# A change to a kernel

A Trainium2 kernel in Tile. Each change is traced through the code before it is run; then its result is given, and at the end why.

## The inputs

From the reference program:

~~~python
kernel_name = 'mk_adj_preln_d4_adj_512_9f3484'
~~~

The reference program's inputs, by name, type and shape:

~~~text
x: float32 [3327, 512]
adj: int32 [3327, 3327]
L0_gnn_W: float32 [8, 512, 64]
L0_gnn_a1: float32 [8, 64]
L0_gnn_a2: float32 [8, 64]
L1_gnn_W: float32 [512, 512]
L1_gnn_a_l: float32 [4, 128]
L1_gnn_a_r: float32 [4, 128]
L2_gnn_W: float32 [512, 512]
L2_gnn_a: float32 [1, 8, 128]
L3_gnn_W_self: float32 [512, 512]
L3_gnn_b_self: float32 [512]
L3_gnn_W_nb: float32 [512, 512]
L3_gnn_b_nb: float32 [512]
L3_gnn_W_comb: float32 [1024, 512]
L3_gnn_b_comb: float32 [512]
~~~

## The kernel

This version passes the check below. Parts that the changes do not touch are left out, as marked.

~~~python
from contextlib import ExitStack
import concourse.bass as bass
import concourse.tile as tile
from concourse import mybir
from concourse.masks import make_identity
from concourse._compat import with_exitstack
F32 = mybir.dt.float32
BF16 = mybir.dt.bfloat16
I32 = mybir.dt.int32
U32 = mybir.dt.uint32
FP8 = mybir.dt.float8e4
F32R = mybir.dt.float32r
# ... lines 13 to 17 left out
P = 128
# ... lines 19 to 21 left out
BIG = 2.0 ** 30
S2_MAX = 30.0
S_CLIP = 40.0
GP_ON_DVE = [(5, 12, 19), tuple(range(18, 26)), (4, 9, 14, 19, 24)]
KIND = "bssvv"
@with_exitstack
def tile_gnn(ctx: ExitStack, tc: tile.TileContext, x, adj, W0, a01, W1, al, ar, W2, a2,
             Ws, bs, Wn, bn, Wc, bc, out):
    nc = tc.nc
    N, D = x.shape
    NT = (N + P - 1) // P
    KC = D // P
    main = ctx.enter_context(ExitStack())
    def pn(t):
        return min(P, N - t * P)
    PER = 4
    chunks = [(t, min(PER, NT - t)) for t in range(0, NT, PER)]
    where = {t0 + k: (c, k) for c, (t0, n) in enumerate(chunks) for k in range(n)}
    JG = [(0, 6), (6, 6), (12, 6), (18, 4), (22, 4)]
    JM = max(n for _, n in JG)
    jwhere = {j0 + i: (g, i) for g, (j0, n) in enumerate(JG) for i in range(n)}
    heads = [8, 4, 8]
    WMAX = PER * P
    const = main.enter_context(tc.tile_pool(name="const", bufs=1))
    dram = main.enter_context(tc.tile_pool(name="scratch", bufs=1, space=DRAM))
    ps = main.enter_context(tc.tile_pool(name="ps", bufs=2, space=PSUM))
# ... lines 48 to 61 left out
    bias = const.tile([P, D], F32, name="bias")
# ... lines 63 to 68 left out
    maskd = [[dram.tile([P, nt, nj, P], FP8, name=f"mask_{c}_{g}") for g, (_, nj) in enumerate(JG)]
             for c, (_, nt) in enumerate(chunks)]
    s1d = [dram.tile([NT, H, P], F32, name=f"s1_{l}") for l, H in enumerate(heads)]
    def dims(l):
        H = heads[l]
        DA = D // H + 1
        AO = -(-(3 * DA + 1) // 8) * 8 if l != 1 else 3 * DA + 1
        return H, DA, AO, 2 * AO
    abd = []
    for l in range(3):
        H, DA, AO, HW = dims(l)
        if l == 1:
            abd.append([dram.tile([H, 2, P, nj, AO], BF16, name=f"ab{l}_{g}") if KIND[g] == "b" else
                        dram.tile([H, 2, P, nj, 2 * DA], F32, name=f"ab{l}_{g}") for g, (_, nj) in enumerate(JG)])
        else:
            abd.append([dram.tile([H, P, nj, HW], BF16, name=f"ab{l}_{g}") for g, (_, nj) in enumerate(JG)])
# ... lines 85 to 87 left out
    def x_rows(l, t):
        if l == 0:
            return x[t * P:t * P + pn(t), :]
        c, k = where[t]
        return xs[l][c][k * P:k * P + pn(t), :]
    mk = main.enter_context(tc.tile_pool(name="mk", bufs=6))
    work = main.enter_context(ExitStack())
    pre = work.enter_context(tc.tile_pool(name="pre", bufs=2))
    def transposed(src, pool, name, bufs=2, behind=None):
        tp = ps.tile([P, KC, P], F32, name="tp", bufs=2)
        for k in range(KC):
            tr = nc.tensor.transpose(tp[:, k, :], src[:, k * P:(k + 1) * P], ident)
            if k == 0 and behind:
                after(tr, behind)
        dst = pool.tile([P, KC, P], F32, name=name, bufs=bufs)
        copied.append(nc.scalar.copy(dst, tp).ins.name)
        return dst
    def after(inst, name):
        tc.add_manual_dep(inst.ins, name, mybir.DependencyInfo(mybir.DependencyClass.NoSync,
                                                               mybir.DependencyReason.SCHED_ONLY))
    stored = {}
    gone = []
    stats = []
    copied = []
    WW = D // 2 + 8
    def load_comb(i):
        wc = pre.tile([P, KC, 2 * WW], F32, name="w")
        wc = wc[:, :, :D]
        ld = nc.sync.dma_start(wc, Wc[i * D:(i + 1) * D, :].rearrange("(c p) o -> p c o", p=P))
        after(ld, stored["gate"])
        return wc
    class Fusion:
# ... lines 120 to 122 left out
        def load(self, k, behind):
            self.w[k] = pre.tile([P, D], F32, name="xt")
            after(nc.gpsimd.dma_start(self.w[k], self.w_src[k * P:(k + 1) * P, :]), behind)
        def block(self, k, behind):
            w = self.w.pop(k)
            wT = transposed(w, pre, "hT", 2, behind)
            pw = ps.tile([P, D], F32, name="mm")
            for m in range(KC):
                nc.tensor.matmul(pw, wT[:, m, :], self.wc[:, m, :], start=(m == 0), stop=(m == KC - 1))
            nc.scalar.copy(w, pw)
            nc.gpsimd.dma_start(Xd[self.i][k * P:(k + 1) * P, :], w)
        def load_biases(self):
            if self.i == 0:
                after(nc.gpsimd.dma_start(bias, bc.partition_broadcast(P)), stored["gate"])
            self.b = pre.tile([P, KC], F32, name="bv", bufs=1)
            with nc.allow_non_contiguous_dma(reason="512 values"):
                after(nc.gpsimd.dma_start(self.b, self.b_src.rearrange("(c p) -> p c", p=P)), stored["gate"])
        def biases(self, behind):
            pb = ps.tile([P, D], F32, name="mm")
            for m in range(KC):
                mm = nc.tensor.matmul(pb, self.b[:, m:m + 1].to_broadcast([P, P]), self.wc[:, m, :],
                                      start=(m == 0), stop=(m == KC - 1))
                if m == 0:
                    after(mm, behind)
            nc.vector.tensor_add(bias, bias, pb)
    def load_mask(pool, t, g):
        hooks.done += 1
        n = pn(t)
        c, k = where[t]
        j0, nj = JG[g]
        w = min(nj * P, N - j0 * P)
        at = pool.tile([P, JM * P], BF16, name="at", bufs=3)
        if n < P:
            nc.vector.memset(at, 0.0)
        elif w < nj * P:
            nc.vector.memset(at[:, w:nj * P], 0.0)
        ld = nc.gpsimd.dma_start(at[:n, :w], adj[t * P:t * P + n, j0 * P:j0 * P + w])
        if gone:
            after(ld, gone[-2] if len(gone) > 1 else stored[NT - 1])
        tp = ps.tile([P, 8, P], BF16, name="tp", bufs=2)
        for j in range(nj):
# ... lines 164 to 185 stand in the diff
                        loops.append((v[:, k, t0 + k - j0, :].bitcast(U32), dg1[:, t0 + k, :].bitcast(U32)))
            tiles.append(v)
        if self_loops != "later":
            set_loops(loops)
        return (tiles, loops) if self_loops == "later" else tiles
    def set_loops(loops, behind=None):
        for to, d in loops:
            cp = nc.gpsimd.tensor_copy(to, d)
            if behind:
                after(cp, behind)
    class Layer:
        pass
    DH = D // 8
    a_srcs = [a01, (al, ar), (a2[0, :, :DH], a2[0, :, DH:])]
    def open_layer(l):
        L = Layer()
        L.l = l
        L.to_store = []
        if l == 3:
            L.w = []
            for i in range(2):
                w = pre.tile([P, KC, 2 * WW], F32, name="w")[:, :, :D]
                after(nc.sync.dma_start(w, Xd[i].rearrange("(c p) o -> p c o", p=P)), stored["gate"])
                L.w.append(w)
            return L
        H = heads[l]
        DK = D // H
        H2 = H // 2
        w = pre.tile([P, KC, 2 * WW], F32, name="w")[:, :, :2 * (D // 2 + H)]
        L.w = w.rearrange("p c (f o) -> p c f o", f=2)
# ... lines 216 to 229 stand in the diff
                    ld = nc.sync.dma_start(dst, W[k * P:(k + 1) * P, f * (D // 2):(f + 1) * (D // 2)])
                    if l:
                        after(ld, stored["gate"])
        def fold(i, k):
            pr = pre.tile([P, 2, H2, DK], F32, name="e" if l or i else "AB", bufs=1)
            m = (nc.gpsimd if l == 0 and i else nc.vector).tensor_mul(
                pr, L.w[:, k, :, :D // 2].rearrange("p f (g o) -> p f g o", g=H2), av[i])
# ... lines 237 to 248 stand in the diff
        nc.vector.memset(L.s12, 0.0)
        return L
    def norm(xt, pool, behind=None):
        st = pre.tile([P, 6], F32, name="st", bufs=4)
        bn = nc.vector.bn_stats(st, xt)
        if behind:
            after(bn, behind)
        mv = pre.tile([P, 4], F32, name="mv", bufs=4)
        stats.append(nc.vector.bn_aggr(mv[:, 0:2], st).ins.name)
        nc.gpsimd.tensor_scalar(mv[:, 2:3], mv[:, 1:2], EPS, None, op0=ALU.add)
        nc.gpsimd.tensor_tensor(mv[:, 2:3], mv[:, 2:3], neghalf, ALU.pow)
        nc.gpsimd.tensor_scalar(mv[:, 3:4], mv[:, 0:1], mv[:, 2:3], -1.0, op0=ALU.mult, op1=ALU.mult)
        return mv
    def normed(xt, mv, pool, behind=None):
        h = pool.tile([P, D], F32, name="h", bufs=2)
        act = nc.scalar.activation(h, xt, AF.Relu, bias=mv[:, 3:4], scale=mv[:, 2:3])
        if behind:
            after(act, behind)
        return h
    def high(v):
# ... lines 269 to 271 left out
    def pieces(L, t, AB, pool, first, behind=None):
        l = L.l
        g, jj = jwhere[t]
        H, DA, AO, HW = dims(l)
        o, two = (t % 2, 2) if first else (0, 1)
        if o == 0:
            L.pt = pool.tile([P, H, 2, two, AO] if l == 1 else [P, H, two, HW], BF16, name="pt", bufs=3 if first else 2)
        pt = L.pt
        nc.gpsimd.memset(pt[:, :, :, o, 3 * DA:AO] if l == 1 else
                         pt[:, :, o].rearrange("p h (a w) -> p h a w", a=2)[..., 3 * DA:AO], 1.0)
        def dst(s, a):
            if l == 1:
                return pt[:, :, a, o, s * DA:(s + 1) * DA]
            return pt[:, :, o, a * AO + s * DA:a * AO + (s + 1) * DA]
        r = pool.tile([P, 2, H, DA], F32, name="r", bufs=2 if first else 1)
        sb = nc.vector.tensor_sub(r, AB, high(AB))
        if behind:
            after(sb, behind)
        for a in range(2):
            cp = nc.scalar.copy(dst(0, a), high(AB[:, a]))
            if behind:
                after(cp, behind)
        for a in range(2):
            nc.gpsimd.tensor_sub(dst(2, a), r[:, a], high(r[:, a]))
        for a in range(2):
            nc.scalar.copy(dst(1, a), high(r[:, a]))
        js = slice(jj + 1 - two, jj + 1)
        if o == two - 1 and l == 1:
# ... lines 300 to 305 stand in the diff
    def projected(L, t, hT, first):
        l, n = L.l, pn(t)
        H, DA, AO, HW = dims(l)
        H2 = H // 2
# ... lines 310 to 317 stand in the diff
            pws.append(pw)
        return pws
    def scaled(L, t, pws, pool, first, behind=None):
        H, DA, AO, HW = dims(L.l)
        DK, H2 = DA - 1, H // 2
        s2 = L.s12[:, 1, t, :]
        AB = pool.tile([P, 2, H, DA], F32, name="AB", bufs=2 if first else 1)
        ex = nc.scalar.activation(AB[:, 0, :, DK], s2, AF.Exp)
        if behind:
            after(ex, behind)
        nc.scalar.activation(AB[:, 1, :, DK], s2, AF.Exp, scale=SLOPE)
        for f in range(2):
            hs = slice(f * H2, (f + 1) * H2)
            nc.vector.tensor_mul(AB[:, :, hs, :DK],
                                 pws[f][:, None, :D // 2].rearrange("p a (h d) -> p a h d", h=H2).to_broadcast([P, 2, H2, DK]),
                                 AB[:, :, hs, DK:DA].to_broadcast([P, 2, H2, DK]))
        return AB
    def parts(L, t, AB, pool, first, behind=None):
        l = L.l
        g, jj = jwhere[t]
        H, DA, AO, HW = dims(l)
        H2 = H // 2
        if l == 1 and KIND[g] != "b":
            for f in range(2):
                hs = slice(f * H2, (f + 1) * H2)
                pt = pool.tile([P, H2, 2, 2, DA], F32R, name="pt", bufs=2)
                v = pt.rearrange("p h a s d -> p s a h d")
                cp = nc.scalar.copy(v[:, 0], AB[:, :, hs])
                if behind:
                    after(cp, behind)
                nc.vector.tensor_sub(v[:, 1], AB[:, :, hs], v[:, 0].bitcast(F32))
                L.to_store.append((abd[l][g][hs, :, :, jj, :].rearrange("h a p w -> p h a w"),
                                   pt.rearrange("p h a s d -> p h a (s d)").bitcast(F32)))
        else:
            pieces(L, t, AB, pool, first, behind)
        if t == JG[g][0] + JG[g][1] - 1:
            js = slice(JG[g][0], t + 1)
            nc.vector.tensor_scalar(L.ks2[:, js], L.s12[:, 1, js, :], BIG, None, op0=ALU.mult)
            nc.vector.tensor_scalar(L.ns2[:, js], L.s12[:, 1, js, :], -1.0, None, op0=ALU.mult)
    def project_last(L, t, hT, i, behind=None):
        n = pn(t)
        c, kk = where[t]
        g, jj = jwhere[t]
        pw = ps.tile([P, D], F32, name="mm")
        for k in range(KC):
            mm = nc.tensor.matmul(pw, hT[:, k, :], L.w[i][:, k, :], start=(k == 0), stop=(k == KC - 1))
            if k == 0 and behind:
                after(mm, behind)
        L.mm = mm.ins.name
        if i == 0:
            def add():
                y = pre.tile([P, D], F32, name="AB", bufs=1)
                sm = nc.vector.tensor_add(y, pw, bias)
                if behind:
                    after(sm, stats[-chunks[-1][1]])
# ... lines 373 to 376 left out
        else:
            pt = pre.tile([P, 2, D], F32R, name="pt")
            nc.scalar.copy(pt[:, 0], pw)
            nc.vector.tensor_sub(pt[:, 1], pw, pt[:, 0].bitcast(F32))
            nc.sync.dma_start(y2d[g][:, jj], pt.bitcast(F32))
    def send_s1(L, t, pool, first):
        c, k = where[t]
        t0, nt = chunks[c]
        if k + 1 < nt:
            return
        H = heads[L.l]
        tps = ps.tile([PER * H, P], F32, name="mm" if first else "tp", bufs=2)
# ... lines 389 to 392 left out
    def node_stages(L, t, get_x, pool, first=False):
# ... lines 394 to 414 left out
        if first:
            return [lambda: (q.update(x=get_x()), statistics(), relu()), turn,
                    lambda: parts(L, t, scaled(L, t, projected(L, t, q["hT"], first), pool, first), pool, first), send]
        stages = [lambda: q.update(x=get_x()), statistics, relu, turn]
        if L.l == 3:
            return stages + [lambda: project_last(L, t, q["hT"], 1), own]
        return stages + [lambda: q.update(pw=projected(L, t, q["hT"], first)),
                         lambda: q.update(AB=scaled(L, t, q["pw"], pool, first, behind())),
                         lambda: parts(L, t, q["AB"], pool, first, behind()), send]
    def close_terms(L):
        l = L.l
        H = heads[l]
        s2v = L.s12[:, 1].rearrange("p t h -> p h t")
        ex = pre.tile([P, 2 * H], F32, name="ex", bufs=1)
        nc.vector.tensor_reduce(ex[:, :H], s2v, AX.X, ALU.max)
        nc.vector.tensor_reduce(ex[:, H:], s2v, AX.X, ALU.min)
        nc.vector.tensor_scalar(ex[:, H:], ex[:, H:], -1.0, None, op0=ALU.mult)
        tp = ps.tile([2 * H, P], F32, name="tp", bufs=2)
        nc.tensor.transpose(tp, ex, ident)
        m = pre.tile([16, 1], F32, name="mx", bufs=1)
        nc.vector.tensor_reduce(m[:2 * H], tp, AX.X, ALU.max)
        dgm = pre.tile([16, 16], F32, name="dgm", bufs=1)
        nc.vector.tensor_scalar(dgm[:2 * H, :2 * H], ident[:2 * H, :2 * H], m[:2 * H], None, op0=ALU.mult)
        pM = ps.tile([P, 2 * H], F32, name="mm")
        nc.tensor.matmul(pM, ones_row[:2 * H, :], dgm[:2 * H, :2 * H], start=True, stop=True)
        M = pre.tile([P, 2 * H], F32, name="M", bufs=1)
        nc.vector.tensor_copy(M, pM)
        fl = pre.tile([1, 1], F32, name="fl", bufs=1)
        nc.vector.tensor_reduce(fl, M[0:1, :], AX.X, ALU.max)
        nc.vector.tensor_scalar(fl, fl, S2_MAX, None, op0=ALU.is_gt)
        nc.vector.tensor_max(flagf, flagf, fl)
        L.c = pre.tile([P, NT, 2, H], F32, name="cpm")
        Mb = M[:, None, :H].to_broadcast([P, NT, H])
        s1v = L.s12[:, 0]
        uv = pre.tile([P, D], F32, name="e", bufs=1)
        u, v = [uv[:, o:o + NT * H].rearrange("p (t h) -> p t h", h=H) for o in (0, D // 2)]
        nc.vector.tensor_scalar(u, Mb, SLOPE, None, op0=ALU.mult)
        nc.vector.tensor_scalar(v, s1v, 1.0 - SLOPE, None, op0=ALU.mult)
        nc.vector.tensor_sub(L.c[:, :, 0, :], v, u)
        nc.vector.scalar_tensor_tensor(L.c[:, :, 0, :], Mb, -1.0, L.c[:, :, 0, :], op0=ALU.mult, op1=ALU.min)
        nc.vector.tensor_add(v, v, Mb)
        nc.vector.tensor_max(v, v, u)
        nc.vector.tensor_scalar(L.c[:, :, 1, :], v, -1.0, None, op0=ALU.mult)
        nc.scalar.activation(L.c, L.c, AF.Exp)
    class Hooks:
        def __init__(self):
            self.masks, self.tiles, self.flying, self.small, self.done = [], [], [], [], 0
        def run(self, every, n, masks=1, steps=1):
            for st in list(self.flying):
                for _ in range(min(steps, len(st))):
                    st.pop(0)()
                if not st:
                    self.flying.remove(st)
            if self.small:
                self.small.pop(0)()
            if self.tiles and n % every == 0:
                st = self.tiles.pop(0)
                st.pop(0)()
                self.flying.append(st)
            for _ in range(masks):
                if self.masks:
                    self.masks.pop(0)()
        def drain(self):
            while self.tiles or self.flying:
                self.run(1, 0, 0)
    def real(a, g, ks, th):
        nj = JG[g][1]
        k0, k1 = ks[0], ks[-1] + 1
        t = mp.tile([P, 2, nj, P], F32R, name="ts" if KIND[g] == "s" else "tv", bufs=3 if KIND[g] == "s" else 2)
# ... lines 484 to 502 stand in the diff
            for h in range(H):
                if last and h == H - 1:
                    for k in range(nt):
                        x_last[t0 + k] = load_x(l, t0 + k, mp, "A", A_BUFS[l], behind=gone[-1])
                    fusion = close()
                    if fusion:
# ... lines 509 to 516 stand in the diff
                    for g, (_, nj) in enumerate(JG):
                        if l == 1:
                            tl = mp.tile([P, JM * 2 * DA], F32R, name="ab", bufs=7)
                            two = KIND[g] != "b"
                            w = 2 * DA if two else AO
# ... lines 522 to 557 stand in the diff
                deg = l == 0 and h == 0
                for a in range(2 if l == 1 else 1):
                    passes = [(range(k0, min(nt, k0 + 2)), range(NT)) for k0 in range(0, nt, 2)]
                    if c == 0 and h == 0 and a == 0:
                        cut = JG[-1][0]
                        passes = [(ks, range(0, cut)) for ks, _ in passes] + [(ks, range(cut, NT)) for ks, _ in passes]
                    acc = {}
                    for ks, js in passes:
                        thr = {}
                        for j in js:
                            g, jj = jwhere[j]
                            if l == 1 and KIND[g] != "b" and g not in thr:
                                thr[g] = real(a, g, ks, th)
                            for k in ks:
                                if j == 0:
                                    acc[k] = accs.tile([P, 512], F32, name="acc")
                                if g in thr:
                                    mm = nc.tensor.matmul(acc[k][:, :2 * DA], thr[g][:, k - ks[0], jj, :], ab[a][g][:, jj, :],
                                                     start=(j == 0), stop=(j == NT - 1), skip_group_check=True)
                                elif l == 1:
                                    mm = nc.tensor.matmul(acc[k][:, :3 * DA], th[a][g][:, k, jj, :], ab[a][g][:, jj, :3 * DA],
                                                     start=(j == 0), stop=(j == NT - 1), skip_group_check=True)
                                else:
                                    o = 1 if deg else 0
                                    nc.tensor.matmul(acc[k][:, :3 * DA + o], th[0][g][:, k, jj, :],
                                                     ab[0][g][:, jj, :3 * DA + o], start=(j == 0), stop=False,
                                                     skip_group_check=True)
                                    mm = nc.tensor.matmul(acc[k][:, AO:AO + 3 * DA + o], th[1][g][:, k, jj, :],
                                                     ab[0][g][:, jj, AO:AO + 3 * DA + o], start=False, stop=(j == NT - 1),
                                                     skip_group_check=True)
                            if j == JG[3][0]:
                                late = mm.ins.name
                        if l == 2 and last and h == H - 1:
                            load_y2(yp, 0, late)
                        if js[-1] != NT - 1:
                            continue
                        for k in ks:
# ... lines 595 to 600 left out
                            if deg:
                                n = pn(t0 + k)
                                nc.vector.tensor_reduce(deg2[:n, t0 + k:t0 + k + 1],
                                                        acc[k][:n, 3 * DA:AO + 3 * DA + 1:AO], AX.X, ALU.add)
                        gone.append(mm.ins.name)
                        hooks.run(1 if last else 3, hook, 2 if hook % 2 and c == 0 or hook % 3 == 0 and c else 1, 2 if last else 1)
                        hook += 1
                    if a == 0:
                        for pu, mu in flip:
                            nc.vector.tensor_tensor(pu, pu, mu, ALU.bitwise_xor)
                        if h == H - 1 and not last:
                            pending = loops
                if h == H - 1 and not last:
                    set_loops(pending, gone[-2])
# ... lines 615 to 617 left out
                nc.vector.tensor_mul(Rv, Rv, L.c[:, t0:t0 + nt, :, h:h + 1].to_broadcast([P, nt, 2, DA]))
                num = R[:, :, 0, :]
                nc.vector.tensor_add(num[:, :nt], Rv[:, :, 0, :], Rv[:, :, 1, :])
                rc = mp.tile([P, PER, 1], F32, name="rc")
                nc.vector.tensor_scalar(rc[:, :nt], num[:, :nt, DK:DA], S_MIN, None, op0=ALU.max)
                nc.vector.reciprocal(rc[:, :nt], rc[:, :nt])
                for k in range(nt):
                    nc.vector.tensor_scalar(A[k][:, h * DK:(h + 1) * DK], num[:, k, :DK], rc[:, k], None, op0=ALU.mult)
                if deg:
                    dv = slice(t0, t0 + nt)
                    nc.vector.tensor_scalar(rdeg2[:, dv], deg2[:, dv], 2.0, None, op0=ALU.max)
                    nc.vector.reciprocal(rdeg2[:, dv], rdeg2[:, dv])
                if h == H - 2 and not last:
                    while l == 0 and hooks.done < (t0 + nt + chunks[c + 1][1]) * len(JG):
                        hooks.masks.pop(0)()
                    nmasks, loops = mask_tiles(c + 1, "later") if l == 1 else (mask_tiles(c + 1), [])
            masks = nmasks
            hooks.tiles += [node_stages(N_, t0 + k, lambda t=t0 + k, a=A[k]: finish(l, t, a), pre) for k in range(nt)]
        hooks.run(1, 0, 0)
        fusion = close()
        if fusion:
            for k in range(2):
                fusion.block(k, gone[-1])
            fusion.biases(gone[-1])
        adds = run_left()
        hooks.drain()
        for add in adds:
            add()
        if fusion:
            for k in range(2, KC):
                fusion.load(k, gone[-1])
                fusion.block(k, gone[-1])
        for add in run_left():
            add()
    y2 = []
    def load_y2(pool, g, name=None):
        tl = pool.tile([P, JG[g][1], 2, D], F32R, name=f"y2_{g}", bufs=1)
        ld = nc.gpsimd.dma_start(tl.bitcast(F32), y2d[g])
        if name:
            tc.add_manual_dep(ld.ins, name, mybir.DependencyInfo(mybir.DependencyClass.Sync,
                                                                 mybir.DependencyReason.DATA))
        y2.append(tl)
    x_last = {}
    def load_x(l, t, pool, *name, behind=None):
        n = pn(t)
        xt = pool.tile([P, D], F32, name=name[0], bufs=name[1])
        if n < P:
            st = (nc.gpsimd if behind else nc.vector).memset(xt, 0.0)
# ... lines 666 to 673 stand in the diff
        xt = x_last.pop(t) if t in x_last else load_x(l, t, pre, "xt", 2)
        e = pre.tile([P, D], F32, name="e", bufs=1)
        nc.scalar.activation(e, a, AF.Relu, scale=-1.0)
        nc.scalar.activation(e, e, AF.Exp, scale=-1.0)
        nc.vector.scalar_tensor_tensor(e, e, -1.0, a, op0=ALU.add, op1=ALU.max)
        nc.gpsimd.tensor_add(xt, xt, e)
        nc.gpsimd.dma_start(x_rows(l + 1, t), xt[:n])
        return xt
    hooks = Hooks()
    def lay_out(pool, *tags):
        for name, n, dt, bufs in tags:
            pool.tile([P, n], dt, name=name, bufs=bufs)
    left = []
    def run_left():
        adds = [project() for project in left]
        left.clear()
        return adds
    rp = work.enter_context(tc.tile_pool(name="rows", bufs=1))
    lay_out(rp, ("s1b", WMAX, F32, 2))
    masking = ExitStack()
    bp = masking.enter_context(tc.tile_pool(name="pieces", bufs=1))
    lay_out(bp, ("ab", JM * 400, BF16, 7))
    ip = masking.enter_context(tc.tile_pool(name="masks", bufs=1))
    with tc.tile_pool(name="first", bufs=1) as fp:
        lay_out(fp, ("pt", 16 * 400, BF16, 3), ("AB", 1040, F32, 2), ("r", 1040, F32, 2), ("hT", D, F32, 2))
        xa = []
        def first_x(t, lead=6):
            while len(xa) < min(NT, t + lead):
                u = len(xa)
# ... lines 703 to 728 stand in the diff
            yp = main.enter_context(tc.tile_pool(name="early", bufs=1, side="right", reuse_waits="tile"))
        mp = att.enter_context(tc.tile_pool(name=f"att{l}", bufs=1, reuse_waits="tile"))
        lay_out(mp, *tags[l])
        nxt = []
        def open_next():
            nxt.extend([open_layer(l + 1), Fusion(l, load_comb(l)) if l < 2 else None])
            return nxt[0]
        def close():
            return nxt[1]
        attention(L, hooks, open_next, close)
        att.close()
        if l == 0:
            masking.close()
        L = nxt[0]
    dm = const.tile([P, 1], F32, name="dm")
    nc.vector.tensor_reduce(dm, deg2, AX.X, ALU.min)
    dt = ps.tile([1, P], F32, name="tp", bufs=2)
    nc.tensor.transpose(dt, dm, ident)
    dr = const.tile([1, 1], F32, name="dr")
    nc.vector.tensor_reduce(dr, dt, AX.X, ALU.min)
    nc.vector.tensor_scalar(dr, dr, 1.0, None, op0=ALU.is_lt)
    nc.vector.tensor_max(flagf, flagf, dr)
    work.close()
    with tc.tile_pool(name="agg", bufs=1, reuse_waits="tile") as op:
        y2n = [(f"y2_{g}", nj * 2 * D, F32R, 1) for g, (_, nj) in enumerate(JG)]
        lay_out(op, ("y1", D, F32, 3), ("xo", D, F32, 3), ("o", D, F32, 3), y2n[4], ("gap", 40 * 1024, FP8, 1),
                y2n[3], ("mf", JM * P, F32R, 6), y2n[1], y2n[2])
        rows = {}
        def own_rows(t):
            n = pn(t)
# ... lines 759 to 761 left out
            xt = op.tile([P, D], F32, name="xo", bufs=3)
            nc.sync.dma_start(xt[:n], x_rows(3, t))
            rows[t] = y1, xt
        m0 = mask_tiles(0)
        for g in range(1, len(JG)):
# ... lines 767 to 769 left out
        for c, (t0, nt) in enumerate(chunks):
            masks = m0 if c == 0 else mask_tiles(c)
            kss = [range(nt)] if c == 0 else [[k] for k in range(nt)]
            for ks in kss:
                acc = {k: accs.tile([P, 512], F32, name="acc") for k in ks}
                for g, (j0, nj) in enumerate(JG):
                    for k in ks:
                        mf = op.tile([P, JM, P], F32R, name="mf", bufs=6)
                        if g % 2:
                            nc.vector.tensor_copy(mf[:, :nj], masks[g][:, k])
                        else:
                            nc.scalar.copy(mf[:, :nj], masks[g][:, k])
                        for jj in range(nj):
                            for s in range(2):
                                nc.tensor.matmul(acc[k], mf[:, jj, :], y2[g][:, jj, s, :],
                                                 start=(j0 + jj == 0 and s == 0), stop=(j0 + jj == NT - 1 and s == 1))
                for k in ks:
                    t = t0 + k
                    n = pn(t)
                    if t not in rows:
                        own_rows(t)
                    y1, xt = rows[t]
                    o = op.tile([P, D], F32, name="o", bufs=3)
                    nc.vector.scalar_tensor_tensor(o[:n], acc[k][:n], rdeg2[:n, t:t + 1], y1[:n], op0=ALU.mult, op1=ALU.add)
                    nc.vector.scalar_tensor_tensor(o[:n], o[:n], 0.0, xt[:n], op0=ALU.max, op1=ALU.add)
# ... lines 795 to 803 left out
def general_path(ctx: ExitStack, tc: tile.TileContext, x, adj, W0, a01, W1, al, ar, W2, a2,
                 Ws, bs, Wn, bn, Wc, bc, out):
    nc = tc.nc
    N, D = x.shape
    NT = (N + P - 1) // P
    KC = D // P
    HD = 8
    DH = D // HD
    DA = DH + 1
    def pn(t):
        return min(P, N - t * P)
    per = 6
    chunks, t0 = [], 0
# ... lines 817 to 822 left out
    WMAX = max(n for _, n in chunks) * P
# ... lines 824 to 826 left out
    const = ctx.enter_context(tc.tile_pool(name="gp_const", bufs=1))
    dram = ctx.enter_context(tc.tile_pool(name="gp_scratch", bufs=1, space=DRAM))
    ps = ctx.enter_context(tc.tile_pool(name="gp_ps", bufs=2, space=PSUM))
# ... lines 830 to 843 left out
    def x_rows(l, t):
        if l == 0:
            return x[t * P:t * P + pn(t), :]
        c, k = where[t]
        return xs[l][c][k * P:k * P + pn(t), :]
    def layernorm_relu(pool, l, t):
        n = pn(t)
        xt = pool.tile([P, D], F32, name="xt", bufs=3)
        nc.sync.dma_start(xt[:n], x_rows(l, t))
        st = pool.tile([P, 6], F32, name="st")
# ... lines 854 to 863 left out
    def transposed(pool, src, n, name):
        tp = ps.tile([P, KC, P], F32, name="tp")
        for k in range(KC):
            nc.tensor.transpose(tp[:, k, :n], src[:n, k * P:(k + 1) * P], ident[:n, :n])
        dst = pool.tile([P, KC, P], F32, name=name)
# ... lines 869 to 884 left out
    def load_mask(pool, t):
        n = pn(t)
        c, k = where[t]
        cols = slice(k * P, (k + 1) * P)
        for j0 in range(0, NT, QT):
            nj = min(QT, NT - j0)
            w = min(nj * P, N - j0 * P)
            at = pool.tile([P, QT * P], BF16, name="at", bufs=3)
            if n < P:
                nc.vector.memset(at, 0.0)
            elif w < nj * P:
                nc.vector.memset(at[:, w:nj * P], 0.0)
            nc.gpsimd.dma_start(at[:n, :w], adj[t * P:t * P + n, j0 * P:j0 * P + w])
            tp = ps.tile([P, 8, P], BF16, name="tp")
            for j in range(nj):
                nc.tensor.transpose(tp[:, j, :], at[:, j * P:(j + 1) * P], identb)
            nc.vector.tensor_scalar(maskT[c][:, j0:j0 + nj, cols], tp[:, :nj, :], 0.0, None, op0=ALU.is_gt, saturate=False)
            if j0 <= t < j0 + nj:
                nc.vector.tensor_scalar(dg[0][:, t, :], tp[:, t - j0, :], 0.0, None, op0=ALU.is_gt, saturate=False)
                nc.vector.tensor_tensor(dg[1][:, t, :], tp[:, t - j0, :], negI, ALU.is_gt, saturate=False)
# ... lines 905 to 907 left out
        dp = ps.tile([P, 1], F32, name="mm")
# ... lines 909 to 919 left out
    def exact_maximum(H, pool, u):
        for c, (t0, nt) in enumerate(chunks):
            w_ = wid[c]
            cm = pool.tile([P, per, HD], F32, name="cm")
            for h in range(H):
                run = pool.tile([P, WMAX], F32, name="run", bufs=1)
# ... lines 926 to 932 left out
                for k in range(nt):
                    n = pn(t0 + k)
                    tp = ps.tile([P, P], F32, name="tp")
                    nc.tensor.transpose(tp[:n], run[:, k * P:k * P + n], ident)
                    nc.vector.tensor_reduce(cm[:n, k, h:h + 1], tp[:n], AX.X, ALU.max)
            for k in range(nt):
                n = pn(t0 + k)
                tp = ps.tile([HD, P], F32, name="tp")
# ... lines 941 to 957 left out
    def attention(l, H, w_src, a_src):
        DK = D // H
        sub = HD // H
        rows = dram.tile([H, 2, N], F32, name=f"growterms{l}")
        with tc.tile_pool(name=f"gp_pre{l}", bufs=2) as pre:
# ... lines 963 to 967 left out
            with tc.tile_pool(name=f"gp_score{l}", bufs=2) as sp:
# ... lines 969 to 975 left out
            s1 = pre.tile([HD, N], F32, name="s1", bufs=1)
            def project(lp, t, hT):
                n = pn(t)
                pw = ps.tile([P, D], F32, name="mm")
# ... lines 980 to 982 left out
                p2 = ps.tile([P, HD], F32, name="mm")
# ... lines 984 to 987 left out
                p1 = ps.tile([HD, P], F32, name="mm")
# ... lines 989 to 991 left out
            with tc.tile_pool(name=f"gp_ln{l}", bufs=2) as lp:
                held = None
                for t in range(NT):
# ... lines 995 to 997 left out
                    hT = transposed(lp, h, pn(t), "hT")
# ... lines 999 to 1006 left out
                pm = ps.tile([P, D], F32, name="mm")
# ... lines 1008 to 1011 left out
            with tc.tile_pool(name=f"gp_rows{l}", bufs=2) as rp:
                row_terms(l, H, rp, s1, rows)
        with tc.tile_pool(name=f"gp_main{l}", bufs=2) as mp:
            def normalise(c, g, acc, A):
                _, nt = chunks[c]
# ... lines 1017 to 1019 left out
                tp = ps.tile([P, nt, DA], F32, name="tp")
# ... lines 1021 to 1029 left out
            def finish(c, A):
                t0, nt = chunks[c]
                for k in range(nt):
                    t = t0 + k
                    n = pn(t)
                    xt = mp.tile([P, D], F32, name="xt")
# ... lines 1036 to 1088 left out
    gp = ctx.enter_context(tc.tile_pool(name="gp_agg", bufs=1))
    wx = [gp.tile([P, KC, D], F32, name=f"wx{i}") for i in range(2)]
    bias = gp.tile([P, D], F32, name="bias")
    with tc.tile_pool(name="gp_fuse", bufs=1) as fp:
# ... lines 1093 to 1096 left out
        for i, (w_src, b_src) in enumerate(((Ws, bs), (Wn, bn))):
# ... lines 1098 to 1101 left out
            for k in range(KC):
                wT = transposed(fp, w[:, k, :], P, "wT")
                pw = ps.tile([P, D], F32, name="mm")
# ... lines 1105 to 1107 left out
        pb = ps.tile([P, D], F32, name="mm")
# ... lines 1109 to 1114 left out
    with tc.tile_pool(name="gp_ln3", bufs=2) as lp:
# ... lines 1116 to 1122 left out
    with tc.tile_pool(name="gp_out", bufs=2) as op:
# ... lines 1124 to 1135 left out
        def dense(t, ag):
            n = pn(t)
            tp = ps.tile([P, KC, P], F32, name="tp")
# ... lines 1139 to 1142 left out
            hT = op.tile([P, KC, P], F32, name="hT")
            nc.vector.tensor_copy(hT[:, :, :n], tp[:, :, :n])
            aT = transposed(op, ag, n, "aT")
            po = ps.tile([P, D], F32, name="mm")
# ... lines 1147 to 1150 left out
            xt = op.tile([P, D], F32, name="xt")
# ... lines 1152 to 1166 left out
def kernel(**inputs):
# ... lines 1168 to 1174 left out
    for name in _INS:
        a = _np.ascontiguousarray(inputs[name])
        arrays[f"in_{name}_dram"] = a
        args.append(nc.dram_tensor(f"in_{name}_dram", a.shape, _mybir.dt.from_np(a.dtype), kind="ExternalInput").ap())
# ... lines 1179 to 1184 left out
~~~

## The check

Each version is built for the chip and then run in the instruction-level simulator with its race detector on. The run must end, and the outputs must be finite and agree with the reference within bounds. A version can fail by a data race, a semaphore race, a deadlock, NaN or inf, wrong values, a read of memory that it has not written, or a refusal by the build. The simulator fills memory that was never written with NaN and refuses most reads of bytes that still belong to an earlier tile. Tile gives a tile its slot at its first write; tiles of one tag take their slots in the order in which the code first writes them, while other ready work may be reordered; a deadlock over slots is found when the kernel is built.

## Change 1, to the kernel above

~~~diff
--- before.py
+++ after.py
@@ -164,22 +164,26 @@
             tr = nc.tensor.transpose(tp[:, j, :], at[:, j * P:(j + 1) * P], identb)
             if j == 0 and gone:
                 after(tr, gone[-1])
-        st = pool.tile([P, JM, P], FP8, name="st", bufs=3)
-        nc.vector.tensor_scalar(st[:, :nj], tp[:, :nj], 0.0, 2.0, op0=ALU.is_gt, op1=ALU.mult, saturate=False)
+        if c == 0:
+            st = masks0[g][:, k]
+        else:
+            st = pool.tile([P, JM, P], FP8, name="st", bufs=3)[:, :nj]
+        nc.vector.tensor_scalar(st, tp[:, :nj], 0.0, 2.0, op0=ALU.is_gt, op1=ALU.mult, saturate=False)
         if j0 <= t < j0 + nj:
             d = pool.tile([P, P], BF16, name="d", bufs=1)
             nc.vector.tensor_tensor(d, tp[:, t - j0, :], negI, ALU.is_gt)
             nc.vector.tensor_scalar(dg1[:, t, :], d, 2.0, None, op0=ALU.mult, saturate=False)
-        nc.sync.dma_start(maskd[c][g][:, k], st[:, :nj])
-    def mask_tiles(c, self_loops=False, early=False):
+        nc.sync.dma_start(maskd[c][g][:, k], st)
+    def mask_view(c, g):
+        nt, nj = chunks[c][1], JG[g][1]
+        m = mk.tile([P, PER * JM * P], FP8, name="m")
+        return m[:, :nt * nj * P].rearrange("p (k j i) -> p k j i", k=nt, j=nj)
+    def mask_tiles(c, self_loops=False):
         t0, nt = chunks[c]
         tiles, loops = [], []
         for g, (j0, nj) in enumerate(JG):
-            m = mk.tile([P, PER * JM * P], FP8, name="m")
-            v = m[:, :nt * nj * P].rearrange("p (k j i) -> p k j i", k=nt, j=nj)
-            ld = nc.sync.dma_start(v, maskd[c][g])
-            if early and c == 0:
-                after(ld, stored[21])
+            v = mask_view(c, g)
+            nc.sync.dma_start(v, maskd[c][g])
             if self_loops:
                 for k in range(nt):
                     if j0 <= t0 + k < j0 + nj:
@@ -216,14 +220,15 @@
         av = []
         for i in range(2):
             av.append(pre.tile([P, 2, H2, DK], F32, name="h"))
-            ld = nc.sync.dma_start(av[i].rearrange("p f h d -> p (f h) d"), a_srcs[l][i].partition_broadcast(P))
+            ld = (nc.sync if l or i == 0 else nc.scalar).dma_start(av[i].rearrange("p f h d -> p (f h) d"),
+                                                                   a_srcs[l][i].partition_broadcast(P))
             if l:
                 after(ld, stored["gate"])
         for k in range(KC):
             for f in range(2):
                 dst = L.w[:, k, f, :D // 2]
                 if l == 0:
-                    nc.sync.dma_start(dst.rearrange("p (g o) -> p g o", g=H2),
+                    (nc.scalar if f else nc.sync).dma_start(dst.rearrange("p (g o) -> p g o", g=H2),
                                       W0[f * H2:(f + 1) * H2, k * P:(k + 1) * P, :].rearrange("h p o -> p h o"))
                 else:
                     W = (W1, W2)[l - 1]
@@ -237,12 +242,7 @@
             if gone:
                 after(m, gone[-1])
             nc.vector.tensor_reduce(L.w[:, k, :, D // 2 + i * H2:D // 2 + (i + 1) * H2], pr, AX.X, ALU.add)
-        folds = [lambda i=i, k=k: fold(i, k) for i in range(2) for k in range(KC)]
-        if l:
-            hooks.small = folds
-        else:
-            for f in folds:
-                f()
+        hooks.small = [lambda i=i, k=k: fold(i, k) for k in range(KC) for i in range(2)]
         L.ks2 = pre.tile([P, NT, H], F32, name="ks2")
         L.ns2 = pre.tile([P, NT, H], F32, name="ns2")
         L.s12 = pre.tile([P, 2, NT, H], F32, name="s12", bufs=1)
@@ -300,6 +300,9 @@
             for a in range(2):
                 L.to_store.append((abd[l][g][:, a, :, js, :].rearrange("h p j w -> p h j w"), pt[:, :, a]))
         elif first and o == two - 1:
+            if g not in ahead:
+                ahead[g] = pieces_tile(L, bp, g)
+            nc.sync.dma_start(ahead[g][:, js], pt[:, 0])
             stored[t] = nc.sync.dma_start(abd[l][g][:, :, js, :].rearrange("h p j w -> p h j w"), pt).ins.name
         elif o == two - 1:
             L.to_store.append((abd[l][g][:, :, js, :].rearrange("h p j w -> p h j w"), pt))
@@ -310,8 +313,11 @@
         pws = []
         for f in range(2):
             pw = (accs if first else ps).tile([P, D // 2 + H], F32, name="acc" if first else "mm")
-            for k in range(KC):
-                L.mm = nc.tensor.matmul(pw, hT[:, k, :], L.w[:, k, f, :], start=(k == 0), stop=(k == KC - 1)).ins.name
+            cuts = [0, D // 2, D // 2 + H] if first and t < 2 else [0, D // 2 + H]
+            for o, e in zip(cuts, cuts[1:]):
+                for k in range(KC):
+                    L.mm = nc.tensor.matmul(pw[:, o:e], hT[:, k, :], L.w[:, k, f, o:e], start=(k == 0),
+                                            stop=(k == KC - 1)).ins.name
             nc.vector.tensor_scalar(L.s12[:n, :, t, f * H2:(f + 1) * H2],
                                     pw[:n, D // 2:].rearrange("p (i h) -> p i h", i=2), -S_CLIP, S_CLIP,
                                     op0=ALU.max, op1=ALU.min)
@@ -484,19 +490,42 @@
         (nc.scalar.copy if KIND[g] == "s" else nc.vector.tensor_copy)(t[:, :k1 - k0, :nj], th[a][g][:, k0:k1])
         return t
     ahead = {}
-    def load_pieces(L, pool, g, h):
+    early = {}
+    def pieces_tile(L, pool, g):
         nj = JG[g][1]
         HW = dims(L.l)[3]
         tl = pool.tile([P, JM * HW], BF16, name="ab", bufs=7)
-        v = tl[:, :nj * HW].rearrange("p (j w) -> p j w", j=nj)
-        return v, nc.sync.dma_start(v, abd[L.l][g][h])
+        return tl[:, :nj * HW].rearrange("p (j w) -> p j w", j=nj)
+    def matrices(L, nt, h, g, s1v, mask, pt, gt):
+        l = L.l
+        j0, nj = JG[g]
+        gv, pv = [t[:, :nt * nj * P].rearrange("p (k j i) -> p k j i", k=nt, j=nj) for t in (gt, pt)]
+        gu, pu = [t[:, :nt * nj * P].bitcast(U32) for t in (gt, pt)]
+        mu = mask.rearrange("p k j i -> p (k j i)").bitcast(U32)
+        def compare(jj):
+            j = j0 + jj
+            if j in GP_ON_DVE[l]:
+                nc.vector.tensor_scalar(gv[:, :, jj, :], s1v, L.ns2[:, j, h:h + 1], 2.0,
+                                        op0=ALU.is_gt, op1=ALU.mult, saturate=False)
+            else:
+                nc.scalar.activation(gv[:, :, jj, :], s1v, AF.Relu, bias=L.ks2[:, j, h:h + 1], scale=BIG,
+                                     saturate=False)
+        def split():
+            nc.vector.tensor_tensor(pu, gu, mu, ALU.bitwise_and)
+            if l != 1:
+                nc.vector.tensor_tensor(gu, pu, mu, ALU.bitwise_xor)
+        return pv, gv, (pu, mu), [lambda jj=jj: compare(jj) for jj in range(nj)] + [split]
+    def score_rows(l, t0, nt, h):
+        s1b = rp.tile([P, WMAX], F32, name="s1b", bufs=2)
+        v = s1b[:, :nt * P].rearrange("p (k i) -> p k i", k=nt)
+        nc.sync.dma_start(v, s1d[l][t0:t0 + nt, h, :].partition_broadcast(P))
+        return v
     def attention(L, hooks, open_next, close):
         l = L.l
         H, DA, AO, HW = dims(l)
         DK = DA - 1
-        masks = mask_tiles(0, l == 1, l == 0)
+        masks = mask_tiles(0, l == 1) if l else masks0
         for c, (t0, nt) in enumerate(chunks):
-            W = nt * P
             last = c + 1 == len(chunks)
             A = [mp.tile([P, D], F32, name="A", bufs=A_BUFS[l]) for _ in range(nt)]
             hook = 0
@@ -509,8 +538,7 @@
                         fusion.load_biases()
                         fusion.load(0, gone[-1])
                         fusion.load(1, gone[-1])
-                s1b = rp.tile([P, WMAX], F32, name="s1b", bufs=2)
-                nc.sync.dma_start(s1b[:, :W].rearrange("p (k i) -> p k i", k=nt), s1d[l][t0:t0 + nt, h, :].partition_broadcast(P))
+                s1v = early.pop("s1") if "s1" in early else score_rows(l, t0, nt, h)
                 ab = []
                 for a in range(2 if l == 1 else 1):
                     row = []
@@ -522,36 +550,28 @@
                             v = (tl if two else tl.bitcast(BF16))[:, :nj * w].rearrange("p (j w) -> p j w", j=nj)
                             ld = nc.sync.dma_start(v.bitcast(F32) if two else v, abd[l][g][h, a])
                         else:
-                            v, ld = ahead.pop(g) if g in ahead else load_pieces(L, mp if l else bp, g, h)
+                            if g in ahead:
+                                v = ahead.pop(g)
+                            else:
+                                v = pieces_tile(L, mp if l else bp, g)
+                                ld = nc.sync.dma_start(v, abd[l][g][h])
                         row.append(v)
                     ab.append(row)
                 if c == 0 and h == 1:
                     stored["gate"] = ld.ins.name
                     N_ = open_next()
-                s1v = s1b[:, :W].rearrange("p (k i) -> p k i", k=nt)
                 th, flip = [[], []], []
-                for g, (j0, nj) in enumerate(JG):
-                    pt = mp.tile([P, PER * JM * P], FP8, name="tht", bufs=10 if l == 1 else 7)
-                    gt = pt if l == 1 else mp.tile([P, PER * JM * P], FP8, name="gt", bufs=7)
-                    gv = gt[:, :nt * nj * P].rearrange("p (k j i) -> p k j i", k=nt, j=nj)
-                    pv = pt[:, :nt * nj * P].rearrange("p (k j i) -> p k j i", k=nt, j=nj)
-                    for jj in range(nj):
-                        j = j0 + jj
-                        if j in GP_ON_DVE[l]:
-                            nc.vector.tensor_scalar(gv[:, :, jj, :], s1v, L.ns2[:, j, h:h + 1], 2.0,
-                                                    op0=ALU.is_gt, op1=ALU.mult, saturate=False)
-                        else:
-                            nc.scalar.activation(gv[:, :, jj, :], s1v, AF.Relu, bias=L.ks2[:, j, h:h + 1], scale=BIG,
-                                                 saturate=False)
-                    flat = "p k j i -> p (k j i)"
-                    mu = masks[g].rearrange(flat).bitcast(U32)
-                    gu = gt[:, :nt * nj * P].bitcast(U32)
-                    pu = pt[:, :nt * nj * P].bitcast(U32)
-                    nc.vector.tensor_tensor(pu, gu, mu, ALU.bitwise_and)
-                    if l == 1:
-                        flip.append((pu, mu))
+                for g in range(len(JG)):
+                    if g in early:
+                        pv, gv = early.pop(g)
                     else:
-                        nc.vector.tensor_tensor(gu, pu, mu, ALU.bitwise_xor)
+                        pt = mp.tile([P, PER * JM * P], FP8, name="tht", bufs=10 if l == 1 else 7)
+                        gt = pt if l == 1 else mp.tile([P, PER * JM * P], FP8, name="gt", bufs=7)
+                        pv, gv, words, steps = matrices(L, nt, h, g, s1v, masks[g], pt, gt)
+                        for step in steps:
+                            step()
+                        if l == 1:
+                            flip.append(words)
                     th[0].append(pv)
                     th[1].append(gv)
                 R = mp.tile([P, PER, 2, DA], F32, name="R", bufs=1)
@@ -666,8 +686,8 @@
             if behind:
                 after(st, behind)
         ld = (nc.gpsimd if behind else nc.sync).dma_start(xt[:n], x_rows(l, t))
-        if behind:
-            after(ld, behind)
+        if behind or l == 0:
+            after(ld, behind or gone[0])
         return xt
     def finish(l, t, a):
         n = pn(t)
@@ -703,26 +723,42 @@
                 xt = fp.tile([P, D], F32, name="xt", bufs=7)
                 if pn(u) < P:
                     nc.vector.memset(xt, 0.0)
-                nc.sync.dma_start(xt[:pn(u)], x_rows(0, u))
+                (nc.scalar if u else nc.sync).dma_start(xt[:pn(u)], x_rows(0, u))
                 xa.append(xt)
             return xa[t]
         first_x(0, 2)
         L = open_layer(0)
-        hooks.masks = [lambda t=t, g=g: load_mask(ip, t, g) for t in range(NT) for g in range(len(JG))]
+        masks0 = [mask_view(0, g) for g in range(len(JG))]
+        order = [(t, g) for g in range(len(JG)) for t in range(PER)]
+        order += [(t, g) for t in range(PER, NT) for g in range(len(JG))]
+        hooks.masks = [lambda t=t, g=g: load_mask(ip, t, g) for t, g in order]
         hooks.tiles = [node_stages(L, t, lambda t=t: first_x(t), fp, True) for t in range(NT)]
-        n = 0
+        folds, hooks.small = hooks.small, []
+        for n in range(2):
+            hooks.run(1, 0, 0)
+        for f in folds:
+            f()
         while hooks.tiles or hooks.flying:
+            n += 1
             hooks.run(1, 0, 1 if n >= 4 and hooks.done < 20 else 0)
-            for g, (j0, nj) in enumerate(JG[:-1]):
-                if n == j0 + nj + 2:
-                    ahead[g] = load_pieces(L, bp, g, 0)
-            n += 1
+            if n == 8:
+                early["s1"] = score_rows(0, 0, PER, 0)
+            for g in range(3):
+                if n == (9, 16, 23)[g]:
+                    if g == 0:
+                        b = pre.tile([P, KC, 2 * WW], F32, name="w").rearrange("p c o -> p (c o)")
+                    else:
+                        b = pre.tile([P, 8, 1, 400], BF16, name="pt", bufs=2).rearrange("p h o w -> p (h o w)")
+                    b = b.bitcast(FP8)
+                    s = PER * JM * P
+                    pv, gv, _, hooks.small = matrices(L, PER, 0, g, early["s1"], masks0[g], b[:, :s], b[:, s:2 * s])
+                    early[g] = pv, gv
     A, R = [("A", D, F32, n) for n in A_BUFS], ("R", PER * 2 * 129, F32, 1)
     ab, gt, tht = ("ab", JM * 400, BF16, 7), ("gt", PER * JM * P, FP8, 7), ("tht", PER * JM * P, FP8, 7)
     tags = [[A[0], R, tht, ("gap", 15 * 1024, FP8, 1), gt],
             [A[1], ("ab", JM * 258, F32R, 7), R, ("ts", 2 * JM * P, F32R, 3), ("tv", 2 * 4 * P, F32R, 2), tht[:3] + (10,)],
             [A[2], ab, ("R", PER * 2 * 65, F32, 1), tht, gt]]
-    hooks.masks = [lambda t=t, g=g: load_mask(ip, t, g) for t in range(NT) for g in range(len(JG))][hooks.done:]
+    hooks.masks = [lambda t=t, g=g: load_mask(ip, t, g) for t, g in order[hooks.done:]]
     for l in range(3):
         att = ExitStack()
         if l == 2:
~~~

### Trace

1. Hunks, in order.
 - `load_mask`: for `c == 0` the mask goes into `masks0[g][:, k]` (pool `mk`, tag `m`) instead of `st`; it is still stored to `maskd`.
 - `mask_view` split out of `mask_tiles`; the `early` argument is dropped.
 - `open_layer`: half of the layer-0 weight loads move to `nc.scalar`; folds always go to `hooks.small`, k outermost.
 - `pieces`: an added DMA from `pt[:, 0]` to `ahead[g][:, js]` (pool `bp`, tag `ab`).
 - `projected`: column cuts for `first and t < 2`, in one PSUM tile.
 - `pieces_tile`, `matrices`, `score_rows` and `early` are new; `attention` uses them and `masks0`.
 - `load_x`: for layer 0 a scheduling edge on `gone[0]`.
 - First phase: new mask order, two runs before the folds, `early["s1"]` at n = 8, early matrices at n = 9, 16, 23 through `hooks.small`, in borrowed `pre` tiles `w` and `pt`.

2. Sizes. JG covers 6+6+6+4+4 = 26 tiles. `parts` fills `ks2` only at a group's last tile, 25 for group 4, so NT = 26. PER = 4. A chunk-0 mask group is at most 4*6*128 = 3072 bytes per partition.

3. Masks. Does `masks0[g][:, k]` fit `tp[:, :nj]`? The view is [P, 4, nj, 128], so the slice is [P, nj, 128]; shapes agree. `order` starts with g outermost, t = 0..3: 20 entries, all in chunk 0. `load_mask` runs at n = 4..23, one a trip: group 0 at 4..7, group 1 at 8..11, group 2 at 12..15. Five `m` tiles are used of six, first written in group order. `order[hooks.done:]` then starts at entry 20. Nothing is skipped.

4. Weights and folds. Layer 0 loads over two queues write disjoint slices, which Tile's dependency tracking covers. Two runs happen before the folds: tile 0 start, then tile 0 `turn` with tile 1 start. The first projection is at n = 1, after `f()` for every fold, so the appended score columns have a writer. With `folds, hooks.small = hooks.small, []` those entries cannot be popped twice.

5. Column cuts. Does the second group's `start=True` harm the first group in the bank? With D = 512, H = 8 the cuts are 0, 256, 264. The k loop for 0:256 completes before 256:264 starts. The Trainium skill states, on the PSUM page, that a first matmul clears written bits but not data, so the finished 256 columns remain. Closed.

6. `ahead`. For l = 0, DA = 65, AO = 200, HW = 400. `ahead[g]` is [P, nj, 400]; `js` spans two tiles, matching `pt[:, 0]` = [P, 2, 400]. All groups have even starts and lengths, so each pair stays in its group and every row gets written. Five of seven `ab` slots are used. `attention` then pops each for h = 0, and at h = 1 `ahead` is empty, so `ld` is assigned before `stored["gate"] = ld.ins.name`.

7. Borrowed tiles. `w` is 4*528*4 = 8448 bytes and `pt` 8*400*2 = 6400 bytes; both hold 2s = 6144. Tag `w` has two slots: layer-0 weights and group 0's matrices; the next `w` comes at h = 1, after the h = 0 matmuls that free one. `pt` has two: groups 1 and 2. The first-phase `pieces` use pool `fp`, so these `pre` slots have not been written earlier by the printed code.

8. Stage count of the first phase. `node_stages` with `first` returns four stages: start, `turn`, parts, `send`. `run` advances flying tiles, pops one `small`, then starts one tile. After the two preliminary runs, loop trip n starts tile n+1, turns tile n, does parts of tile n-1 and sends tile n-2. Tile 25 starts at n = 24, turns at 25, has its parts at 26, is sent at 27. Both lists are then empty, so the loop stops after n = 27.

9. Are the `ks2` columns ready for the early compares? Group 0's last tile 5 gets parts at n = 6, group 1's tile 11 at 12, group 2's tile 17 at 18; the compares start at 10, 17, 24. `early["s1"]` at n = 8 needs tiles 0..3 sent, and tile 3 is sent at n = 5. Closed.

10. Do the early steps all run? `matrices` returns 6 compares plus `split`: 7 steps.
 - Group 0: set after the run at n = 9, popped at 10..16. Seven, and at 16 the pop precedes the replacement.
 - Group 1: set at 16, popped at 17..23. Seven.
 - Group 2: set at 23, popped at 24, 25, 26, 27. Four: compares jj = 0..3. Compares jj = 4 and 5 and `split` stay in `hooks.small`.

11. Does anything run those three before use? After the loop come only `tags` and `hooks.masks = ...`; no printed line empties `small`. In `attention`, c = 0, h = 0, `if g in early: pv, gv = early.pop(g)` takes group 2 without running steps. `passes` there is (0,1) and (2,3) over j 0..21, then both over 22..25. The first pass reads `th[0][2][:, k, jj, :]` at j = 12..17, and `th[1][2]` likewise. `hooks.run` sits below `if js[-1] != NT - 1: continue`, so neither of the first two passes reaches it. These matmuls are issued before any of the three missing writers.

12. Which bytes are read? `pv` is `b[:, :s]` and its only writer is `split` (`tensor_tensor(pu, gu, mu, ALU.bitwise_and)`). `gv` jj 0..3 holds unmasked compare results; jj 4, 5 were not written. Later in h = 0 the two ending passes pop compares 4 and 5; at h = 1 `open_next()` calls `open_layer(1)`, which replaces `hooks.small` with its folds. `split` for group 2 is therefore never executed. Tile orders a read against writes traced before it, so no wait can rescue a write traced afterwards or not at all.

13. Remaining places. `load_x` uses `gone[0]`; its layer-0 callers run after an attention pass appended to `gone`. `mask_tiles(0, l == 1)` for later layers reads `maskd`, still stored. Neither adds a fault.

14. Weighing. The missing group-2 `split` is certain on every schedule: the first attention pass reads 3072 bytes per partition of `pv` in a `pt` slot of `pre` that nothing has written, plus two unwritten columns of `gv`. The simulator would stop at the read of never-written memory; NaN or wrong sums would be only its later consequence. The forecast is an unwritten read in layer 0, head 0, chunk 0.

Verdict before the run: it reads memory that it has not written, or goes out of bounds (chance of passing: 4 in 100).

### Result

The version read memory that it had not written, or went out of bounds.

~~~text
RuntimeError: Attempt to read data for sbuf tensor pt_1572 (id: 247) accessed memory that's uninitialized
~~~

## Trying a fix

Steps 10 to 12 found this fault. The `pt` of `pt_1572` fits the borrowed `pre` tile of group 2: set at n = 23, its seven steps meet only four trips, so `split` never runs. The repair must run the three remaining steps before `attention` takes `early[2]`.

~~~diff
--- before.py
+++ after.py
@@ -754,4 +754,6 @@
                     pv, gv, _, hooks.small = matrices(L, PER, 0, g, early["s1"], masks0[g], b[:, :s], b[:, s:2 * s])
                     early[g] = pv, gv
+        while hooks.small:
+            hooks.small.pop(0)()
     A, R = [("A", D, F32, n) for n in A_BUFS], ("R", PER * 2 * 129, F32, 1)
     ab, gt, tht = ("ab", JM * 400, BF16, 7), ("gt", PER * JM * P, FP8, 7), ("tht", PER * JM * P, FP8, 7)
~~~

Compares 4 and 5 and the `split` are now traced before the first matmul of `attention`, so Tile makes the matmuls that read group 2's matrices wait for them. Groups 0 and 1 already had seven trips each. The patch adds no tile and no slot; the list is empty before `open_layer(1)` refills it. The remaining risk is a second fault that the stop hid, in the longer lives of the borrowed `w` and `pt` slots or in left-out lines. Chance of passing: 85 in 100.

The patched version passed the check.

The run confirms that draining the queue before `attention` cures the fault, and every hunk of the change stays. It was not run on a chip. The cause's "only four trips" and "three remaining steps" are false: five trips pop, at n = 24 to 28, and two steps remain. "`split` never runs" is false: it runs after its readers. The forecast's "Compares 4 and 5" is only compare 5.

## Why change 1 failed

The deciding rule comes from the code: a queued lambda writes nothing until popped, so its pop has to come before the first reader of what it writes. Before the change the compares and the `bitwise_and` stood in the body of `attention`, ahead of the matmuls, so no queue could leave them behind.

The count needs correcting. `for n in range(2)` leaves n = 1, so the first loop trip is n = 2 and trip n starts tile n. Tile 25 starts at n = 25 and is sent at n = 28, where the loop ends. Five of group 2's seven steps are popped at 24 to 28; compare jj = 5 and `split` remain. The two ending passes of h = 0 pop them, too late.

A chip would be harmed too (not run): head 0 of chunk 0 would use leftover bytes, since `split` is popped only by the `hooks.run` of the second ending pass, after the matmuls that read its output.

The trace in hindsight. The forecast before the first run was right, and by the real cause. Step 10 decided it, by counting seven steps against too few pops; step 11 showed that no printed line runs the rest before the read, and step 12 that `split` is the only writer of `pv`.

Several steps were off by one trip, because the first loop trip is n = 2. In step 4 the first projection is at n = 2. In step 8 trip n starts tile n and the loop stops after n = 28. In step 9 tiles 5, 11 and 17 get parts at n = 7, 13 and 19 and tile 3 is sent at n = 6, still in time.

So step 10 missed a fifth pop, at n = 28, and steps 10 to 12 and 14 wrongly counted compare jj = 4 as missing. Step 12 was also false in saying that `split` is never executed: the two ending passes of h = 0 pop compare jj = 5 and `split`, too late for the read. Step 14 was also false in saying that the first pass reads 3072 bytes per partition of `pv`: with `ks` at 0 and 1 it reads 1536, and the second pass reads the other half.

The result confirms the unwritten read in a `pt` tile. That the column cuts, the `ahead` stores and the `masks0` views do no harm is supported by the patched version, which keeps them and passes.

To carry over. When work is moved into a queue that a loop pops one entry per trip, count the entries added against the pops that come before the first reader of what the entries write. Where the pops are too few, the rest of the queue has to be run before that reader.
